# A change to a kernel

A Trainium2 kernel in Tile for eight cores. Each change is traced through the code before it is run; then its result is given, and at the end why.

## The inputs

From the reference program:

~~~python
kernel_name = 'mk_xattn_ffn_d2_seqx_r8_87b434'
~~~

The reference program's inputs, by name, type and shape, before any split over the cores:

~~~text
x: bfloat16 [32, 64, 512]
ctx_4096: bfloat16 [32, 64, 512]
L0_xattn_Wq: bfloat16 [512, 4096]
L0_xattn_bq: bfloat16 [4096]
L0_xattn_Wkv: bfloat16 [512, 2048]
L0_xattn_bkv: bfloat16 [2048]
L0_xattn_Wo: bfloat16 [4096, 512]
L0_xattn_bo: bfloat16 [512]
L0_ffn_gate_w: bfloat16 [512, 8]
L0_ffn_up_w: bfloat16 [512, 1024]
L0_ffn_down_w: bfloat16 [1024, 512]
L0_ffn_fc1_w: bfloat16 [512, 256]
L0_ffn_fc2_w: bfloat16 [256, 512]
L0_ffn_expert_w: bfloat16 [256, 256]
L0_ffn_ln_gamma: bfloat16 [512]
L0_ffn_ln_beta: bfloat16 [512]
L1_xattn_wq: bfloat16 [512, 512]
L1_xattn_wk: bfloat16 [128, 512]
L1_xattn_wv: bfloat16 [128, 512]
L1_xattn_wo: bfloat16 [512, 512]
L1_xattn_ln_w: bfloat16 [512]
L1_ffn_W_gate: bfloat16 [512, 8]
L1_ffn_b_gate: bfloat16 [8]
L1_ffn_W_e: bfloat16 [8, 512, 512]
L1_ffn_b_e: bfloat16 [8, 512]
~~~

## The kernel

This version passes the check below.

~~~python
import numpy as np
from concourse import mybir
from concourse.libnrt import PhysicalAddress, get_dma_mask_from_physical, logical_to_physical_core_id
from concourse.kernels.custom_comms.operand import DstId, remote_transfer
BF = mybir.dt.bfloat16
H16 = mybir.dt.float16
F32 = mybir.dt.float32
ALU = mybir.AluOpType
ACT = mybir.ActivationFunctionType
AX = mybir.AxisListType
POOL = mybir.EngineType.Pool
CORES = ("core_a", "core_b", "hbm")
EPS = 1e-5
def input_shard_spec():
    return {"x": (CORES, None, None), "ctx_4096": (CORES, None, None)}
def _pa(arm, rank):
    lg = arm.logical - arm.logical % 8 + rank
    return PhysicalAddress.from_phys(logical_to_physical_core_id(lg % 128, arm.node_id_4, trn_type="TRN2"))
def _mask(arm, rank):
    return get_dma_mask_from_physical(_pa(arm, rank).phys, _pa(arm, 0).phys)
def kernel(tc, ins, outs):
    nc = tc.nc
    out = outs[0].rearrange("b s d -> (b s) d").rearrange("(c t p) d -> p c t d", t=2, p=128)
    with (
        tc.sbuf_pool(name="w", bufs=1) as W,
        tc.sbuf_pool(name="big", bufs=4) as BIG,
        tc.sbuf_pool(name="kv8p", bufs=2) as KV8,
        tc.sbuf_pool(name="wo8p", bufs=4) as WO8,
        tc.sbuf_pool(name="a", bufs=1) as A,
        tc.psum_pool(name="ps", bufs=1) as P,
    ):
        _kernel(tc, nc, ins, out, W, BIG, KV8, WO8, A, P)
def _kernel(tc, nc, ins, out, W, BIG, KV8, WO8, A, P):
    nbufs = {"ac0": 1, "ac1": 1, "m0": 1, "x": 1, "m1": 2, "t0": 1, "t1": 1}
    def pst(tag, shape=(128, 512), dt=F32):
        return P.tile(list(shape), dt, name=tag, bufs=nbufs[tag])
    xf = ins["x"].rearrange("b s d -> (b s) d").rearrange("(t p) d -> p t d", p=128)
    cf = ins["ctx_4096"].rearrange("b s d -> (b s) d").rearrange("(t p) d -> p t d", p=128)
    ctx = A.tile([128, 2, 512], BF, name="ctx", tag="prep")
    xb = [A.tile([128, 512], BF, name=f"xb{t}", tag=f"res{t}") for t in range(2)]
    smk = A.tile([128, 128], BF, name="smk")
    smq = A.tile([128, 128], BF, name="smq")
    ident = A.tile([128, 128], BF, name="ident")
    ident16 = A.tile([128, 128], H16, name="ident16")
    warm = A.tile([128, 512], BF, name="warm", tag="vd")
    nc.vector.memset(smk[:], 0.0)
    nc.vector.memset(smq[:], 0.0)
    nc.vector.memset(warm[:], 0.0)
    nc.gpsimd.memset(ident[:], 0.0)
    nc.gpsimd.affine_select(out=ident[:], in_=ident[:], compare_op=ALU.not_equal, fill=1.0, base=0,
                            pattern=[[-1, 128]], channel_multiplier=1)
    nc.vector.tensor_copy(out=ident16[:], in_=ident[:])
    wkv_d = ins["L0_xattn_Wkv"].rearrange("(k p) c -> p k c", p=128)
    Wk0 = KV8.tile([128, 4, 1024], BF, name="kv8")
    Wv0 = KV8.tile([128, 4, 1024], BF, name="kv8")
    with tc.manual_schedule(engines={mybir.EngineType.SP}):
        nc.sync.dma_start(out=ctx[:], in_=cf)
        for lo, hi in ((0, 256), (256, 512), (512, 1024)):
            nc.sync.dma_start(out=Wk0[:, :, lo:hi], in_=wkv_d[:, :, lo:hi])
            if lo == 0:
                nc.sync.dma_start(out=smk[0:16, :], in_=ins["L0_xattn_bkv"].rearrange("(h d) -> h d", d=128))
        for t in range(2):
            nc.sync.dma_start(out=xb[t][:], in_=xf[:, t])
        nc.sync.dma_start(out=smq[0:32, :], in_=ins["L0_xattn_bq"].rearrange("(h d) -> h d", d=128))
        nc.sync.dma_start(out=smq[32:36, :], in_=ins["L1_xattn_ln_w"].rearrange("(h d) -> h d", d=128))
        nc.sync.dma_start(out=Wv0[:], in_=wkv_d[:, :, 1024:2048])
    wq_d = ins["L0_xattn_Wq"].rearrange("(k p) c -> p k c", p=128)
    wo_d = ins["L0_xattn_Wo"].rearrange("(h p) c -> p h c", p=128)
    Wq, Wo = [None] * 4, [None] * 4
    def ld_q(i):
        Wq[i] = BIG.tile([128, 4, 1024], BF, name="big")
        nc.sync.dma_start(out=Wq[i][:], in_=wq_d[:, :, i * 1024:(i + 1) * 1024])
    def ld_o(i):
        Wo[i] = WO8.tile([128, 8, 512], BF, name="wo8")
        nc.sync.dma_start(out=Wo[i][:], in_=wo_d[:, i * 8:(i + 1) * 8, :])
    def load(name, key, kt, cols, pool=None):
        t = pool.tile([128, kt, cols], BF, name="kv8") if pool else W.tile([128, kt, cols], BF, name=name)
        nc.sync.dma_start(out=t[:], in_=ins[key].rearrange("(k p) c -> p k c", p=128))
        return t
    def load_bc(name, ap, cols):
        t = W.tile([128, cols], BF, name=name)
        nc.sync.dma_start(out=t[:], in_=ap[:].partition_broadcast(128))
        return t
    raw8 = W.tile([128, 8, 512], BF, name="raw8", tag="raw8")
    w1 = {}
    with tc.manual_schedule(engines={mybir.EngineType.SP}):
        ld_q(0)
        ld_q(1)
        ld_o(0)
        bo = load_bc("bo", ins["L0_xattn_bo"], 512)
        ld_q(2)
        for nm, rows in (("wk", 128), ("wv", 128), ("wo", 512), ("wq", 512)):
            if rows == 128:
                t = W.tile([128, 1, 512], BF, name="raw_" + nm)
            else:
                t = raw8[:, 4 * (nm == "wo"):4 * (nm == "wo") + 4]
            nc.sync.dma_start(out=t[:, :, :], in_=ins["L1_xattn_" + nm].rearrange("(t p) c -> p t c", p=128))
            w1[nm] = t
        ld_o(1)
        ld_q(3)
        ld_o(2)
        ld_o(3)
        gate0 = load("gate0", "L0_ffn_gate_w", 4, 8)
        fc1 = load("fc1", "L0_ffn_fc1_w", 4, 256)
        up = load("up", "L0_ffn_up_w", 4, 1024, KV8)
        exw = load("exw", "L0_ffn_expert_w", 2, 256)
        fc2 = load("fc2", "L0_ffn_fc2_w", 2, 512)
        gamma = load_bc("gamma", ins["L0_ffn_ln_gamma"], 512)
        beta = load_bc("beta", ins["L0_ffn_ln_beta"], 512)
        down = load("down", "L0_ffn_down_w", 8, 512, KV8)
        bgate = load_bc("bgate", ins["L1_ffn_b_gate"], 8)
        gate1 = load("gate1", "L1_ffn_W_gate", 4, 8)
        be = W.tile([128, 8, 512], BF, name="be", tag="raw8")
        nc.sync.dma_start(out=be[:], in_=ins["L1_ffn_b_e"][:].partition_broadcast(128))
        We = []
        we_d = ins["L1_ffn_W_e"].rearrange("e (k p) h -> p e k h", p=128)
        for e2 in range(4):
            wt = BIG.tile([128, 2, 4, 512], BF, name="big")
            for e in range(2):
                nc.sync.dma_start(out=wt[:, e], in_=we_d[:, e2 * 2 + e])
            We.append(wt)
    mhalf = A.tile([128, 1], F32, name="mhalf")
    nc.vector.memset(mhalf[:], -0.5)
    mq = A.tile([128, 8], BF, name="mq")
    nc.gpsimd.memset(mq[:], 1.0)
    nc.gpsimd.affine_select(out=mq[:], in_=mq[:], compare_op=ALU.is_ge, fill=0.0, base=0,
                            pattern=[[-16, 8]], channel_multiplier=1)
    nc.gpsimd.affine_select(out=mq[:], in_=mq[:], compare_op=ALU.is_ge, fill=0.0, base=15,
                            pattern=[[16, 8]], channel_multiplier=-1)
    onesbd = A.tile([128, 4, 8, 16], BF, name="onesbd")
    nc.gpsimd.memset(onesbd[:], 0.0)
    for j in range(4):
        nc.gpsimd.memset(onesbd[0:64, j, 2 * j, :], 1.0)
        nc.gpsimd.memset(onesbd[64:128, j, 2 * j + 1, :], 1.0)
    def rstd_of(pool, src, tag, a=1.0, b=EPS):
        st = pool.tile([128, 6], F32, name="st" + tag)
        mvv = pool.tile([128, 2], F32, name="mv" + tag)
        ve = pool.tile([128, 1], F32, name="ve" + tag)
        rs = pool.tile([128, 1], F32, name="rs" + tag)
        nc.vector.bn_stats(out=st[:], in_=src)
        nc.vector.bn_aggr(out=mvv[:], in_=st[:])
        nc.vector.tensor_scalar(out=ve[:], in0=mvv[:, 1:2], scalar1=a, scalar2=b, op0=ALU.mult, op1=ALU.add)
        nc.gpsimd.tensor_tensor(out=rs[:], in0=ve[:], in1=mhalf[:], op=ALU.pow)
        return mvv[:, 0:1], rs[:]
    def norm_x(pool, src, tag, a=1.0, b=EPS):
        m, rs = rstd_of(pool, src, tag, a, b)
        xn = pool.tile([128, 512], H16, name="xn" + tag)
        nc.vector.tensor_scalar(out=xn[:], in0=src, scalar1=m, scalar2=rs, op0=ALU.subtract, op1=ALU.mult)
        return xn
    def trans(tag, src, dst, ptag, eng=None):
        tp = pst(ptag, (128, 4, 128), H16)
        for k in range(4):
            nc.tensor.transpose(tp[:, k, :], src[:, k * 128:(k + 1) * 128], ident16[:])
        nc.vector.tensor_copy(out=dst, in_=tp[:])
    cT = A.tile([128, 4, 256], BF, name="cT")
    acc = [pst("ac0"), pst("ac1")]
    kbd = A.tile([128, 4, 8, 64], BF, name="kbd")
    vbd = A.tile([128, 4, 4, 8, 16], BF, name="vbd")
    wq1T = W.tile([128, 4, 4, 128], BF, name="wq1T")
    wo1T = W.tile([128, 4, 512], BF, name="wo1T")
    xres, oTs, box = [], {}, {}
    def wo(g, t):
        for h in range(g * 4, g * 4 + 4):
            nc.tensor.matmul(acc[t][:], lhsT=oTs[g, t][:, h % 4], rhs=Wo[h // 8][:, h % 8, :],
                             start=(h == 0), stop=(h == 31))
    with tc.sbuf_pool(name="h", bufs=1, reuse_waits="tile") as Hp:
        def ht(t, shape, dt, name, bufs=1):
            return Hp.tile(list(shape), dt, name=f"{name}_{t}", bufs=bufs)
        xnT = A.tile([128, 4, 256], H16, name="xnT")
        kT = A.tile([128, 8, 256], BF, name="kT")
        v = A.tile([128, 2, 1024], BF, name="v")
        ckv = A.tile([128, 16], F32, name="ckv")
        cq = A.tile([128, 36], F32, name="cq")
        with tc.manual_schedule(engines={mybir.EngineType.PE}):
            ps = pst("m1")
            for i in range(7):
                nc.tensor.matmul(ps[:], lhsT=warm[:, 0:128], rhs=warm[:], start=True, stop=True)
            for t in range(2):
                tp = pst("t%d" % t, (128, 4, 128), BF)
                for k in range(4):
                    nc.tensor.transpose(tp[:, k, :], ctx[:, t, k * 128:(k + 1) * 128], ident[:])
                if t == 0:
                    nc.scalar.copy(out=cT[:, :, t * 128:(t + 1) * 128], in_=tp[:])
                else:
                    nc.vector.tensor_copy(out=cT[:, :, t * 128:(t + 1) * 128], in_=tp[:])
            xn = [norm_x(Hp, xb[t][:], f"_{t}") for t in range(2)]
            for g2 in range(4):
                ps = pst("m0" if g2 % 2 else "x")
                for i in range(2):
                    g = g2 * 2 + i
                    for k in range(4):
                        nc.tensor.matmul(ps[:, i * 256:(i + 1) * 256], lhsT=Wk0[:, k, g * 128:(g + 1) * 128], rhs=cT[:, k, :],
                                         start=(k == 0), stop=(k == 3))
                if g2 == 0:
                    tp = pst("m1", (128, 128), BF)
                    nc.tensor.transpose(tp[:], smk[:], ident[:])
                    nc.vector.tensor_copy(out=ckv[:], in_=tp[:, 0:16])
                for i in range(2):
                    g = g2 * 2 + i
                    nc.scalar.activation(out=kT[:, g, :], in_=ps[:, i * 256:(i + 1) * 256], func=ACT.Identity,
                                         bias=ckv[:, g:g + 1])
            tp = pst("m1", (128, 128), BF)
            nc.tensor.transpose(tp[:], smq[:], ident[:])
            nc.vector.tensor_copy(out=cq[:], in_=tp[:, 0:36])
            for i in range(4):
                t, c = i // 2, i % 2
                ps = pst("m1")
                for k in range(4):
                    nc.tensor.matmul(ps[:], lhsT=cT[:, k, t * 128:(t + 1) * 128],
                                     rhs=Wv0[:, k, c * 512:(c + 1) * 512], start=(k == 0), stop=(k == 3))
                nc.vector.tensor_copy(out=v[:, t, c * 512:(c + 1) * 512], in_=ps[:])
                if i < 2:
                    trans("0", xn[i], xnT[:, :, i * 128:(i + 1) * 128], "t%d" % i)
        for t in range(2):
            xr = A.tile([128, 512], F32, name=f"S0{t}")
            nc.gpsimd.tensor_tensor(out=xr[:], in0=xb[t][:], in1=bo[:], op=ALU.add)
            xres.append(xr)
        sc0 = 1.0 / np.sqrt(128.0)
        pns = {}
        def att_q(g, t, qtag, stag, eng):
            qT = Hp.tile([128, 2, 4, 64], BF, name="qT", bufs=3)
            ps = pst(qtag, (128, 4, 128))
            for i in range(4):
                h = g * 4 + i
                for k in range(4):
                    nc.tensor.matmul(ps[:, i], lhsT=Wq[h // 8][:, k, (h % 8) * 128:(h % 8 + 1) * 128],
                                     rhs=xnT[:, k, t * 128:(t + 1) * 128], start=(k == 0), stop=(k == 3))
            if eng == "v":
                for b in range(2):
                    nc.vector.tensor_tensor(out=qT[:, b], in0=ps[:, :, b * 64:(b + 1) * 64],
                                            in1=cq[:, g * 4:g * 4 + 4].unsqueeze(2).broadcast_to([128, 4, 64]), op=ALU.add)
            else:
                for i in range(4):
                    nc.scalar.activation(out=qT[:, :, i, :], in_=ps[:, i].rearrange("p (b l) -> p b l", b=2), func=ACT.Identity,
                                         bias=cq[:, g * 4 + i:g * 4 + i + 1])
            ps = pst(stag, (128, 2, 2, 64))
            for hp in range(2):
                for b2 in range(2):
                    b = t * 2 + b2
                    nc.tensor.matmul(ps[:, hp, b2, :], lhsT=qT[:, b2, hp * 2:hp * 2 + 2, :],
                                     rhs=kT[:, g, b * 64:(b + 1) * 64], start=True, stop=True)
            ps = ps[:].rearrange("p b c k -> p (b c) k")
            mx = Hp.tile([128, 4], F32, name="mx", bufs=3)
            sm = Hp.tile([128, 4, 64], F32, name="sm", bufs=3)
            p = Hp.tile([128, 4, 64], H16, name="p", bufs=3)
            pn = Hp.tile([128, 4, 64], H16, name="pn", bufs=3)
            sums = Hp.tile([128, 4], F32, name="sums", bufs=3)
            rc = Hp.tile([128, 4], F32, name="rc", bufs=3)
            nc.vector.reduce_max(out=mx[:], in_=ps, axis=AX.X)
            nc.vector.tensor_tensor(out=sm[:], in0=ps, in1=mx[:].unsqueeze(2).broadcast_to([128, 4, 64]), op=ALU.subtract)
            nc.scalar.activation(out=p[:], in_=sm[:], func=ACT.Exp, scale=sc0)
            nc.vector.reduce_sum(out=sums[:], in_=p[:], axis=AX.X)
            nc.vector.reciprocal(out=rc[:], in_=sums[:])
            nc.gpsimd.tensor_tensor(out=pn[:], in0=p[:], in1=rc[:].unsqueeze(2).broadcast_to([128, 4, 64]), op=ALU.mult)
            pns[g, t] = pn
        def att_o(g, t, ttag):
            pn = pns.pop((g, t))
            tp = pst(ttag, (128, 2, 128), H16)
            for i in range(2):
                nc.tensor.transpose(tp[:, i, :], pn[:, 2 * i:2 * i + 2, :], ident16[:])
            pT = Hp.tile([128, 2, 128], H16, name="pT", bufs=3)
            nc.vector.tensor_copy(out=pT[:], in_=tp[:])
            oT = oTs[g, t] = Hp.tile([128, 4, 2, 64], BF, name=f"oT{t}", bufs=4)
            po = [pst("m1", (128, 4, 64)) for _ in range(2)]
            for b2 in range(2):
                nc.tensor.matmul(po[b2][:], lhsT=v[b2 * 64:(b2 + 1) * 64, t, g * 128:(g + 1) * 128],
                                 rhs=pT[b2 * 64:(b2 + 1) * 64], start=True, stop=True)
            for b2 in range(2):
                nc.scalar.activation(out=oT[:, :, b2, :], in_=po[b2][:], func=ACT.Identity, bias=ckv[:, 8 + g:9 + g])
        wkT = W.tile([128, 4, 128], BF, name="wkT")
        wvT = W.tile([128, 4, 128], BF, name="wvT")
        k1T = A.tile([128, 4, 64], BF, name="k1T")
        vd = A.tile([128, 4, 128], BF, name="vd", tag="vd")
        def prep_kv():
            cTd = box["cTd"] = A.tile([128, 4, 4, 2, 64], BF, name="cTd", tag="prep")
            for nm, dst in (("wk", wkT), ("wv", wvT)):
                tp = pst("t1", (128, 4, 128), BF)
                for k in range(4):
                    nc.tensor.transpose(tp[:, k, :], w1[nm][:, 0, k * 128:(k + 1) * 128], ident[:])
                nc.vector.tensor_copy(out=dst[:], in_=tp[:])
            for i in range(2):
                nc.gpsimd.tensor_copy(out=cTd[:, :, :, i, :], in_=cT[:].rearrange("p k (b l) -> p k b l", b=4))
        def prep_kv2():
            ps = pst("t1")
            for k in range(4):
                nc.tensor.matmul(ps[:, 0:256], lhsT=wkT[:, k, :], rhs=cT[:, k, :], start=(k == 0), stop=(k == 3))
            nc.vector.tensor_copy(out=k1T[:], in_=ps[:, 0:256].rearrange("p (b l) -> p b l", b=4))
            for b in range(4):
                nc.gpsimd.tensor_tensor(out=kbd[:, b], in0=k1T[:, b:b + 1, :].broadcast_to([128, 8, 64]),
                                        in1=mq[:].unsqueeze(2).broadcast_to([128, 8, 64]), op=ALU.mult)
        def prep_kv3():
            ps = pst("t1")
            for b in range(4):
                for k in range(4):
                    nc.tensor.matmul(ps[:, b * 128:(b + 1) * 128], lhsT=box["cTd"][:, k, b], rhs=wvT[:, k, :], start=(k == 0), stop=(k == 3))
            nc.vector.tensor_copy(out=vd[:].rearrange("p b c -> p (b c)"), in_=ps[:])
            for b in range(4):
                nc.gpsimd.tensor_tensor(out=vbd[:, b].rearrange("p j g d -> p j (g d)"),
                                        in0=vd[:, b:b + 1].broadcast_to([128, 4, 128]),
                                        in1=onesbd[:].rearrange("p j g d -> p j (g d)"), op=ALU.mult)
        def prep_q(t):
            tp = pst("t1", (128, 4, 128), BF)
            for k in range(4):
                nc.tensor.transpose(tp[:, k, :], w1["wq"][:, t, k * 128:(k + 1) * 128], ident[:])
            for k in range(4):
                nc.vector.tensor_scalar(
                    out=wq1T[:, k, :, t * 32:(t + 1) * 32].rearrange("p r (g d) -> p g r d", g=2),
                    in0=tp[:, k, :].rearrange("p (g r d) -> p g r d", g=2, r=4),
                    scalar1=cq[:, 32 + k:33 + k], scalar2=None, op0=ALU.mult)
        def prep_o(r):
            tp = pst("t1", (128, 4, 128), BF)
            for t in range(4):
                nc.tensor.transpose(tp[:, t, :], box["wop"][:, t, r, :], ident[:])
            nc.vector.tensor_copy(out=wo1T[:, r], in_=tp[:].rearrange("p t c -> p (t c)"))
        def prep_wop():
            wop = box["wop"] = A.tile([128, 4, 4, 128], BF, name="wop", tag="prep")
            for t in range(4):
                nc.gpsimd.tensor_copy(out=wop[:, t].rearrange("p r (g d) -> p r g d", g=8),
                                      in_=w1["wo"][:, t, :].rearrange("p (g r d) -> p r g d", g=8, r=4))
        def run(units, qtags, stag, ttag, eng, extra):
            n = len(units)
            for i in range(n + 2):
                if i < n:
                    att_q(*units[i], qtags[i % len(qtags)], stag, eng)
                if 1 <= i < n + 1:
                    att_o(*units[i - 1], ttag)
                for fn in extra.get(i, ()):
                    fn()
                if i >= 2:
                    wo(*units[i - 2])
        x1, x2, x3, nT1 = [None] * 2, [None] * 2, [None] * 2, [None] * 2
        def x1_of(t):
            x1[t] = A.tile([128, 512], F32, name=f"S1{t}")
            nc.vector.tensor_tensor(out=x1[t][:], in0=acc[t][:], in1=xres[t][:], op=ALU.add)
            xn = norm_x(Hp, x1[t][:], f"_{t}")
            nT1[t] = ht(t, (128, 4, 128), H16, "nT", 2)
            trans("", xn, nT1[t][:], f"t{t}")
        def ffn(t):
            nT = nT1[t]
            x1b = A.tile([128, 512], F32, name=f"S0{t}")
            nc.gpsimd.tensor_tensor(out=x1b[:], in0=x1[t][:], in1=beta[:], op=ALU.add)
            ps = pst(f"t{t}")
            for c in range(2):
                for k in range(4):
                    nc.tensor.matmul(ps[:, c * 128:(c + 1) * 128], lhsT=fc1[:, k, c * 128:(c + 1) * 128], rhs=nT[:, k, :],
                                     start=(k == 0), stop=(k == 3))
            for k in range(4):
                nc.tensor.matmul(ps[:, 256:264], lhsT=nT[:, k, :], rhs=gate0[:, k, :], start=(k == 0), stop=(k == 3))
            lat = ht(t, (128, 2, 128), BF, "lat")
            nc.vector.tensor_copy(out=lat[:].rearrange("p a b -> p (a b)"), in_=ps[:, 0:256])
            lg = ht(t, (128, 8), F32, "lg")
            nc.vector.tensor_copy(out=lg[:], in_=ps[:, 256:264])
            hT = ht(t, (128, 8, 128), BF, "hT")
            for half in range(2):
                ps = pst(f"ac{t}" if half else f"m{t}")
                for i in range(4):
                    c = half * 4 + i
                    for k in range(4):
                        nc.tensor.matmul(ps[:, i * 128:(i + 1) * 128], lhsT=up[:, k, c * 128:(c + 1) * 128], rhs=nT[:, k, :],
                                         start=(k == 0), stop=(k == 3))
                rl = ht(t, (128, 512), BF, "m1", 4)
                nc.scalar.activation(out=rl[:], in_=ps[:], func=ACT.Relu)
                nc.vector.tensor_tensor(out=hT[:, half * 4:half * 4 + 4, :].rearrange("p a b -> p (a b)"), in0=rl[:], in1=rl[:], op=ALU.mult)
                if half == 0:
                    ps = pst(f"t{t}")
                    for c in range(2):
                        for k in range(2):
                            nc.tensor.matmul(ps[:, c * 128:(c + 1) * 128], lhsT=exw[:, k, c * 128:(c + 1) * 128], rhs=lat[:, k, :],
                                             start=(k == 0), stop=(k == 1))
                    eo = ht(t, (128, 2, 128), BF, "eo")
                    nc.scalar.copy(out=eo[:].rearrange("p a b -> p (a b)"), in_=ps[:, 0:256])
            top = ht(t, (128, 8), F32, "top")
            nc.vector.max(out=top[:], in_=lg[:])
            rw = ht(t, (128, 1), F32, "rw")
            nc.vector.tensor_tensor(out=rw[:], in0=top[:, 0:1], in1=top[:, 1:2], op=ALU.add)
            ps = pst(f"t{t}")
            for k in range(2):
                nc.tensor.matmul(ps[:], lhsT=eo[:, k, :], rhs=fc2[:, k, :], start=(k == 0), stop=(k == 1))
            routed = ht(t, (128, 512), F32, "z", 3)
            nc.scalar.activation(out=routed[:], in_=ps[:], func=ACT.Copy, scale=rw[:])
            ps = pst(f"m{t}")
            for c in range(8):
                nc.tensor.matmul(ps[:], lhsT=hT[:, c, :], rhs=down[:, c, :], start=(c == 0), stop=(c == 7))
            f = ht(t, (128, 512), F32, "f")
            nc.vector.tensor_tensor(out=f[:], in0=ps[:], in1=routed[:], op=ALU.add)
            m, rs = rstd_of(Hp, f[:], f"_{t}")
            fg = ht(t, (128, 512), F32, "z", 3)
            nc.vector.scalar_tensor_tensor(out=fg[:], in0=f[:], scalar=m, in1=gamma[:], op0=ALU.subtract, op1=ALU.mult)
            x2[t] = A.tile([128, 512], F32, name=f"S1{t}")
            nc.vector.scalar_tensor_tensor(out=x2[t][:], in0=fg[:], scalar=rs, in1=x1b[:], op0=ALU.mult, op1=ALU.add)
        def attn1(t):
            xn = norm_x(Hp, x2[t][:], f"_{t}", a=1.0 + EPS, b=EPS * EPS)
            nT = ht(t, (128, 4, 128), H16, "nT", 2)
            trans("", xn, nT[:], f"t{t}")
            q1 = ht(t, (128, 2, 4, 64), BF, "q1")
            ps = pst(f"m{t}")
            for r in range(4):
                for k in range(4):
                    nc.tensor.matmul(ps[:, r * 128:(r + 1) * 128], lhsT=wq1T[:, k, r, :], rhs=nT[:, k, :], start=(k == 0), stop=(k == 3))
            nc.scalar.copy(out=q1[:].rearrange("p b r l -> p r b l"), in_=ps[:].rearrange("p (r b l) -> p r b l", r=4, b=2))
            oT1 = ht(t, (128, 4, 2, 64), BF, "oT1")
            for b2 in range(2):
                po = pst(f"ac{t}", (128, 2, 2, 2, 64))
                for rp in range(2):
                    ps = pst(f"m{t}", (128, 8, 64))
                    nc.tensor.matmul(ps[:], lhsT=q1[:, b2, rp * 2:rp * 2 + 2, :], rhs=kbd[:, 2 * t + b2], start=True, stop=True)
                    mx = ht(t, (128, 8), F32, "mx", 2)
                    sm = ht(t, (128, 8, 64), F32, "z", 3)
                    p = ht(t, (128, 8, 64), H16, "m1", 4)
                    nc.vector.reduce_max(out=mx[:], in_=ps[:], axis=AX.X)
                    nc.vector.tensor_tensor(out=sm[:], in0=ps[:], in1=mx[:].unsqueeze(2).broadcast_to([128, 8, 64]), op=ALU.subtract)
                    nc.scalar.activation(out=p[:], in_=sm[:], func=ACT.Exp, scale=0.25)
                    tp = pst(f"t{t}", (128, 4, 128), H16)
                    for j in range(4):
                        nc.tensor.transpose(tp[:, j, :], p[:, 2 * j:2 * j + 2, :], ident16[:])
                    pT = ht(t, (128, 4, 128), H16, "m1", 4)
                    nc.scalar.copy(out=pT[:], in_=tp[:])
                    for i, mat in ((0, vbd[:, 2 * t + b2]), (1, onesbd)):
                        for j in range(4):
                            nc.tensor.matmul(po[:, i, rp], lhsT=mat[:, j], rhs=pT[:, j, :], start=(j == 0), stop=(j == 3))
                rc = ht(t, (128, 256), F32, "z", 3)
                nc.vector.reciprocal(out=rc[:], in_=po[:, 1].rearrange("p a r l -> p (a r l)"))
                nc.vector.tensor_tensor(out=oT1[:, :, b2, :], in0=po[:, 0].rearrange("p a r l -> p (a r) l"),
                                        in1=rc[:].rearrange("p (a l) -> p a l", a=4), op=ALU.mult)
            ps = pst(f"m{t}")
            for r in range(4):
                nc.tensor.matmul(ps[:], lhsT=oT1[:, r], rhs=wo1T[:, r], start=(r == 0), stop=(r == 3))
            x3[t] = A.tile([128, 512], F32, name=f"S0{t}")
            nc.vector.tensor_tensor(out=x3[t][:], in0=ps[:], in1=x2[t][:], op=ALU.add)
        res = [A.tile([128, 512], BF, name=f"res{t}", tag=f"res{t}") for t in range(2)]
        mnT, mk = [None] * 2, [None] * 2
        def moe_gate(t):
            xn = norm_x(Hp, x3[t][:], f"_{t}")
            nT = mnT[t] = ht(t, (128, 4, 128), H16, "nT", 2)
            trans("", xn, nT[:], f"t{t}")
            ps = pst(f"t{t}")
            for k in range(4):
                nc.tensor.matmul(ps[:, 0:8], lhsT=nT[:, k, :], rhs=gate1[:, k, :], start=(k == 0), stop=(k == 3))
            lg = ht(t, (128, 8), F32, "lg")
            nc.vector.tensor_tensor(out=lg[:], in0=ps[:, 0:8], in1=bgate[:], op=ALU.add)
            top = ht(t, (128, 8), F32, "top")
            nc.vector.max(out=top[:], in_=lg[:])
            mk[t] = ht(t, (128, 8), F32, "mk")
            nc.vector.tensor_scalar(out=mk[t][:], in0=lg[:], scalar1=top[:, 1:2], scalar2=0.5, op0=ALU.is_ge, op1=ALU.mult)
        def moe_full(t):
            macc = None
            for e in range(8):
                ps = pst(("m0", "x", "ac0")[e % 3])
                for k in range(4):
                    nc.tensor.matmul(ps[:], lhsT=mnT[t][:, k, :], rhs=We[e // 2][:, e % 2, k, :], start=(k == 0), stop=(k == 3))
                z = ht(t, (128, 512), F32, "z", 3)
                nc.vector.tensor_tensor(out=z[:], in0=ps[:], in1=be[:, e], op=ALU.add)
                y = ht(t, (128, 512), BF, "m1", 4)
                nc.scalar.activation(out=y[:], in_=z[:], func=ACT.Relu, scale=mk[t][:, e:e + 1])
                if macc is None:
                    macc = y
                else:
                    n = ht(t, (128, 512), BF, "m1", 4) if e < 7 else ht(t, (128, 512), F32, "f")
                    nc.gpsimd.tensor_tensor(out=n[:], in0=macc[:], in1=y[:], op=ALU.add)
                    macc = n
            nc.vector.tensor_tensor(out=res[t][:], in0=macc[:], in1=x3[t][:], op=ALU.add)
        def moe_half(t, hf):
            c = slice(hf * 256, hf * 256 + 256)
            macc = None
            for e2 in range(4):
                ps = pst(f"m{t}" if e2 % 3 else f"ac{t}", (128, 2, 256))
                for e in range(2):
                    for k in range(4):
                        nc.tensor.matmul(ps[:, e], lhsT=mnT[t][:, k, :], rhs=We[e2][:, e, k, c], start=(k == 0), stop=(k == 3))
                z = ht(t, (128, 2, 256), F32, "z", 3)
                nc.vector.tensor_tensor(out=z[:], in0=ps[:], in1=be[:, 2 * e2:2 * e2 + 2, c], op=ALU.add)
                y = ht(t, (128, 2, 256), BF, "m1", 4)
                for e in range(2):
                    nc.scalar.activation(out=y[:, e], in_=z[:, e], func=ACT.Relu, scale=mk[t][:, 2 * e2 + e:2 * e2 + e + 1])
                if macc is None:
                    macc = y
                elif e2 < 3:
                    n = ht(t, (128, 2, 256), BF, "m1", 4)
                    nc.vector.tensor_tensor(out=n[:], in0=macc[:], in1=y[:], op=ALU.add)
                    macc = n
                    if e2 == 2:
                        xs = ht(t, (128, 256), F32, "xs")
                        nc.gpsimd.tensor_tensor(out=xs[:], in0=macc[:, 0], in1=x3[t][:, c], op=ALU.add)
                        xs2 = ht(t, (128, 256), F32, "xs2")
                        nc.gpsimd.tensor_tensor(out=xs2[:], in0=macc[:, 1], in1=xs[:], op=ALU.add)
                else:
                    xs3 = ht(t, (128, 256), F32, "xs")
                    nc.vector.tensor_tensor(out=xs3[:], in0=y[:, 0], in1=xs2[:], op=ALU.add)
                    nc.vector.tensor_tensor(out=res[t][:, c], in0=y[:, 1], in1=xs3[:], op=ALU.add)
        order = "AAABAABAABA"
        cnt = {"A": 0, "B": 0}
        units = []
        for c in order:
            units.append((cnt[c], "AB".index(c)))
            cnt[c] += 1
        extra = {5: (prep_kv,), 6: (prep_kv2,), 7: (prep_kv3, prep_wop), 8: (lambda: prep_q(0), lambda: prep_q(1)),
                 9: (lambda: prep_q(2), lambda: prep_q(3)), 10: (lambda: prep_o(0), lambda: prep_o(1)),
                 11: (lambda: prep_o(2), lambda: prep_o(3))}
        run(units, ("m0", "x"), "t0", "t1", "s", extra)
        x1_of(0)
        ffn(0)
        attn1(0)
        moe_gate(0)
        run([(g, 1) for g in range(cnt["B"], 8)], ("x",), "t1", "t1", "s", {})
        x1_of(1)
        ffn(1)
        attn1(1)
        gath = [WO8.tile([128, 7, 512], BF, name="wo8"), WO8.tile([128, 2, 7, 256], BF, name="wo8")]
        for t in range(2):
            g2 = gath[t][:].rearrange("p a c -> p (a c)") if t == 0 else gath[t][:].rearrange("p a b c -> p (a b c)")
            for c in range(4):
                nc.vector.memset(g2[:, c * 896:(c + 1) * 896], 0.0)
        pid = nc.sync.partition_id()
        with tc.collective(replica_groups=[list(range(8))], shared_outs=[gath[0][:], gath[1][:]], sems=3) as cc:
            def send(i, src, dst, acq):
                for arm in tc.SwitchCoreId([POOL], n=512):
                    rank = arm.logical % 8
                    root = _pa(arm, 0)
                    if rank != 0:
                        cc.remote_dma_fused([remote_transfer(
                            dst_ids=[DstId(rid=root.rid, pnc=root.pnc)],
                            dma_engine_mask=_mask(arm, rank),
                            remote_sem=cc.sems[i].sem,
                            src=src, dst=dst(rank - 1))])
                    else:
                        cc.wait_entry_barrier(synchronizes=[acq])
                        cc.wait_inc(cc.sems[i], sum(_mask(arm, r).bit_count() for r in range(1, 8)), acquire=[acq])
            moe_full(0)
            send(0, res[0][:], lambda r: gath[0][:, r], gath[0][:])
            nc.sync.dma_start(out=out[:, 0, 0], in_=res[0][:], cond=(pid == 0))
            nc.sync.dma_start(out=out[:, 1:8, 0], in_=gath[0][:], cond=(pid == 0))
            moe_gate(1)
            for hf in range(2):
                c = slice(hf * 256, hf * 256 + 256)
                moe_half(1, hf)
                send(1 + hf, res[1][:, c], lambda r: gath[1][:, hf, r], gath[1][:, hf])
                nc.sync.dma_start(out=out[:, 0, 1, c], in_=res[1][:, c], cond=(pid == 0))
                nc.sync.dma_start(out=out[:, 1:8, 1, c], in_=gath[1][:, hf], cond=(pid == 0))
~~~

## The check

Each version is built for the chip and then run in the instruction-level simulator with its race detector on. The run must end, and the outputs must be finite and agree with the reference within bounds. A version can fail by a data race, a semaphore race, a deadlock, NaN or inf, wrong values, a read of memory that it has not written, or a refusal by the build. The simulator fills memory that was never written with NaN and refuses most reads of bytes that still belong to an earlier tile. Tile gives a tile its slot at its first write; tiles of one tag take their slots in the order in which the code first writes them, while other ready work may be reordered; a deadlock over slots is found when the kernel is built.

## Change 1, to the kernel above

~~~diff
--- before.py
+++ after.py
@@ -49,7 +49,6 @@
     nc.gpsimd.memset(ident[:], 0.0)
     nc.gpsimd.affine_select(out=ident[:], in_=ident[:], compare_op=ALU.not_equal, fill=1.0, base=0,
                             pattern=[[-1, 128]], channel_multiplier=1)
-    nc.vector.tensor_copy(out=ident16[:], in_=ident[:])
     wkv_d = ins["L0_xattn_Wkv"].rearrange("(k p) c -> p k c", p=128)
     Wk0 = KV8.tile([128, 4, 1024], BF, name="kv8")
     Wv0 = KV8.tile([128, 4, 1024], BF, name="kv8")
@@ -89,13 +88,6 @@
         ld_o(0)
         bo = load_bc("bo", ins["L0_xattn_bo"], 512)
         ld_q(2)
-        for nm, rows in (("wk", 128), ("wv", 128), ("wo", 512), ("wq", 512)):
-            if rows == 128:
-                t = W.tile([128, 1, 512], BF, name="raw_" + nm)
-            else:
-                t = raw8[:, 4 * (nm == "wo"):4 * (nm == "wo") + 4]
-            nc.sync.dma_start(out=t[:, :, :], in_=ins["L1_xattn_" + nm].rearrange("(t p) c -> p t c", p=128))
-            w1[nm] = t
         ld_o(1)
         ld_q(3)
         ld_o(2)
@@ -108,6 +100,13 @@
         gamma = load_bc("gamma", ins["L0_ffn_ln_gamma"], 512)
         beta = load_bc("beta", ins["L0_ffn_ln_beta"], 512)
         down = load("down", "L0_ffn_down_w", 8, 512, KV8)
+        for nm, rows in (("wk", 128), ("wv", 128), ("wo", 512), ("wq", 512)):
+            if rows == 128:
+                t = W.tile([128, 1, 512], BF, name="raw_" + nm)
+            else:
+                t = raw8[:, 4 * (nm == "wo"):4 * (nm == "wo") + 4]
+            nc.sync.dma_start(out=t[:, :, :], in_=ins["L1_xattn_" + nm].rearrange("(t p) c -> p t c", p=128))
+            w1[nm] = t
         bgate = load_bc("bgate", ins["L1_ffn_b_gate"], 8)
         gate1 = load("gate1", "L1_ffn_W_gate", 4, 8)
         be = W.tile([128, 8, 512], BF, name="be", tag="raw8")
@@ -171,7 +170,8 @@
         v = A.tile([128, 2, 1024], BF, name="v")
         ckv = A.tile([128, 16], F32, name="ckv")
         cq = A.tile([128, 36], F32, name="cq")
-        with tc.manual_schedule(engines={mybir.EngineType.PE}):
+        with tc.manual_schedule(engines={mybir.EngineType.PE, mybir.EngineType.DVE}):
+            nc.vector.tensor_copy(out=ident16[:], in_=ident[:])
             ps = pst("m1")
             for i in range(7):
                 nc.tensor.matmul(ps[:], lhsT=warm[:, 0:128], rhs=warm[:], start=True, stop=True)
@@ -183,7 +183,10 @@
                     nc.scalar.copy(out=cT[:, :, t * 128:(t + 1) * 128], in_=tp[:])
                 else:
                     nc.vector.tensor_copy(out=cT[:, :, t * 128:(t + 1) * 128], in_=tp[:])
-            xn = [norm_x(Hp, xb[t][:], f"_{t}") for t in range(2)]
+            tp = pst("m1", (128, 128), BF)
+            nc.tensor.transpose(tp[:], smk[:], ident[:])
+            nc.vector.tensor_copy(out=ckv[:], in_=tp[:, 0:16])
+            xn = [None] * 2
             for g2 in range(4):
                 ps = pst("m0" if g2 % 2 else "x")
                 for i in range(2):
@@ -191,17 +194,17 @@
                     for k in range(4):
                         nc.tensor.matmul(ps[:, i * 256:(i + 1) * 256], lhsT=Wk0[:, k, g * 128:(g + 1) * 128], rhs=cT[:, k, :],
                                          start=(k == 0), stop=(k == 3))
-                if g2 == 0:
-                    tp = pst("m1", (128, 128), BF)
-                    nc.tensor.transpose(tp[:], smk[:], ident[:])
-                    nc.vector.tensor_copy(out=ckv[:], in_=tp[:, 0:16])
                 for i in range(2):
                     g = g2 * 2 + i
                     nc.scalar.activation(out=kT[:, g, :], in_=ps[:, i * 256:(i + 1) * 256], func=ACT.Identity,
                                          bias=ckv[:, g:g + 1])
+                if g2 < 2:
+                    xn[g2] = norm_x(Hp, xb[g2][:], f"_{g2}")
             tp = pst("m1", (128, 128), BF)
             nc.tensor.transpose(tp[:], smq[:], ident[:])
             nc.vector.tensor_copy(out=cq[:], in_=tp[:, 0:36])
+            for t in range(2):
+                trans("0", xn[t], xnT[:, :, t * 128:(t + 1) * 128], "t%d" % t)
             for i in range(4):
                 t, c = i // 2, i % 2
                 ps = pst("m1")
@@ -209,8 +212,6 @@
                     nc.tensor.matmul(ps[:], lhsT=cT[:, k, t * 128:(t + 1) * 128],
                                      rhs=Wv0[:, k, c * 512:(c + 1) * 512], start=(k == 0), stop=(k == 3))
                 nc.vector.tensor_copy(out=v[:, t, c * 512:(c + 1) * 512], in_=ps[:])
-                if i < 2:
-                    trans("0", xn[i], xnT[:, :, i * 128:(i + 1) * 128], "t%d" % i)
         for t in range(2):
             xr = A.tile([128, 512], F32, name=f"S0{t}")
             nc.gpsimd.tensor_tensor(out=xr[:], in0=xb[t][:], in1=bo[:], op=ALU.add)
@@ -400,28 +401,31 @@
             nc.scalar.copy(out=q1[:].rearrange("p b r l -> p r b l"), in_=ps[:].rearrange("p (r b l) -> p r b l", r=4, b=2))
             oT1 = ht(t, (128, 4, 2, 64), BF, "oT1")
             for b2 in range(2):
-                po = pst(f"ac{t}", (128, 2, 2, 2, 64))
+                po = pst(f"ac{t}", (128, 4, 64))
                 for rp in range(2):
                     ps = pst(f"m{t}", (128, 8, 64))
                     nc.tensor.matmul(ps[:], lhsT=q1[:, b2, rp * 2:rp * 2 + 2, :], rhs=kbd[:, 2 * t + b2], start=True, stop=True)
                     mx = ht(t, (128, 8), F32, "mx", 2)
                     sm = ht(t, (128, 8, 64), F32, "z", 3)
                     p = ht(t, (128, 8, 64), H16, "m1", 4)
+                    pn = ht(t, (128, 8, 64), H16, "m1", 4)
+                    su = ht(t, (128, 8), F32, "su", 2)
+                    rc = ht(t, (128, 8), F32, "rc", 2)
                     nc.vector.reduce_max(out=mx[:], in_=ps[:], axis=AX.X)
                     nc.vector.tensor_tensor(out=sm[:], in0=ps[:], in1=mx[:].unsqueeze(2).broadcast_to([128, 8, 64]), op=ALU.subtract)
                     nc.scalar.activation(out=p[:], in_=sm[:], func=ACT.Exp, scale=0.25)
+                    nc.vector.reduce_sum(out=su[:], in_=p[:], axis=AX.X)
+                    nc.vector.reciprocal(out=rc[:], in_=su[:])
+                    eng = nc.vector if t == 1 and b2 + rp == 2 else nc.gpsimd
+                    eng.tensor_tensor(out=pn[:], in0=p[:], in1=rc[:].unsqueeze(2).broadcast_to([128, 8, 64]), op=ALU.mult)
                     tp = pst(f"t{t}", (128, 4, 128), H16)
                     for j in range(4):
-                        nc.tensor.transpose(tp[:, j, :], p[:, 2 * j:2 * j + 2, :], ident16[:])
+                        nc.tensor.transpose(tp[:, j, :], pn[:, 2 * j:2 * j + 2, :], ident16[:])
                     pT = ht(t, (128, 4, 128), H16, "m1", 4)
                     nc.scalar.copy(out=pT[:], in_=tp[:])
-                    for i, mat in ((0, vbd[:, 2 * t + b2]), (1, onesbd)):
-                        for j in range(4):
-                            nc.tensor.matmul(po[:, i, rp], lhsT=mat[:, j], rhs=pT[:, j, :], start=(j == 0), stop=(j == 3))
-                rc = ht(t, (128, 256), F32, "z", 3)
-                nc.vector.reciprocal(out=rc[:], in_=po[:, 1].rearrange("p a r l -> p (a r l)"))
-                nc.vector.tensor_tensor(out=oT1[:, :, b2, :], in0=po[:, 0].rearrange("p a r l -> p (a r) l"),
-                                        in1=rc[:].rearrange("p (a l) -> p a l", a=4), op=ALU.mult)
+                    for j in range(4):
+                        nc.tensor.matmul(po[:, rp * 2:rp * 2 + 2, :], lhsT=vbd[:, 2 * t + b2, j], rhs=pT[:, j, :], start=(j == 0), stop=(j == 3))
+                nc.scalar.copy(out=oT1[:, :, b2, :], in_=po[:])
             ps = pst(f"m{t}")
             for r in range(4):
                 nc.tensor.matmul(ps[:], lhsT=oT1[:, r], rhs=wo1T[:, r], start=(r == 0), stop=(r == 3))
@@ -487,21 +491,21 @@
                     xs3 = ht(t, (128, 256), F32, "xs")
                     nc.vector.tensor_tensor(out=xs3[:], in0=y[:, 0], in1=xs2[:], op=ALU.add)
                     nc.vector.tensor_tensor(out=res[t][:, c], in0=y[:, 1], in1=xs3[:], op=ALU.add)
-        order = "AAABAABAABA"
+        order = "AAAABAAAA"
         cnt = {"A": 0, "B": 0}
         units = []
         for c in order:
             units.append((cnt[c], "AB".index(c)))
             cnt[c] += 1
-        extra = {5: (prep_kv,), 6: (prep_kv2,), 7: (prep_kv3, prep_wop), 8: (lambda: prep_q(0), lambda: prep_q(1)),
-                 9: (lambda: prep_q(2), lambda: prep_q(3)), 10: (lambda: prep_o(0), lambda: prep_o(1)),
-                 11: (lambda: prep_o(2), lambda: prep_o(3))}
-        run(units, ("m0", "x"), "t0", "t1", "s", extra)
+        run(units, ("m0", "x"), "t0", "t1", "s", {})
         x1_of(0)
         ffn(0)
         attn1(0)
         moe_gate(0)
-        run([(g, 1) for g in range(cnt["B"], 8)], ("x",), "t1", "t1", "s", {})
+        extra = {1: (prep_kv,), 2: (prep_kv2,), 3: (prep_kv3, prep_wop), 4: (lambda: prep_q(0), lambda: prep_q(1)),
+                 5: (lambda: prep_q(2), lambda: prep_q(3)), 6: (lambda: prep_o(0), lambda: prep_o(1)),
+                 7: (lambda: prep_o(2), lambda: prep_o(3))}
+        run([(g, 1) for g in range(cnt["B"], 8)], ("x",), "t1", "t1", "s", extra)
         x1_of(1)
         ffn(1)
         attn1(1)
~~~

### Trace

1. Hunks, in order.
 - The `ident16` copy leaves the preamble and becomes the first line of a `manual_schedule` that now covers PE and DVE.
 - The raw `wk`/`wv`/`wo`/`wq` loads move behind `down` on SP (tags `raw_wk`, `raw_wv`, `raw8`).
 - In the PE/DVE block, the `smk` transpose (PSUM `m1`) moves ahead of the K projections, `norm_x` moves inside the `g2` loop, and both `trans("0", ...)` calls move ahead of the V projections.
 - `attn1` normalises `p` before the transpose: new tiles `pn` (tag `m1_t`, 4 slots), `su` and `rc` (2 slots each). `po` shrinks to `(128, 4, 64)`, and ScalarE evacuates it.
 - `order` becomes `"AAAABAAAA"`. The first `run` gets `{}`, and the `prep_*` calls go to the second `run`.

2. `ident16`. Its readers are `trans`, `att_o` and `attn1`, all issued after the new copy line. `ident` is written by the two gpsimd instructions above it. DVE is held in code order, and this copy waits only on gpsimd, so nothing loops back.

3. Can fixed PE and DVE order cycle? PE runs 7 warm matmuls, the `ctx` transposes into `t0` and `t1`, then the `smk` transpose into `m1`. DVE runs the `ident16` copy, the `cT` copy for t=1, the `ckv` copy, then (after g2=0 and g2=1) the two norms. The norms go out to gpsimd for `pow` with `mhalf`, whose memset is traced earlier. On PE, g2=2 reuses `x`, freed by ScalarE's `kT` activations of g2=0, which need only `ckv`. The `smq` transpose, the two `trans` and the V matmuls follow in the same order on both engines. `m1` has 2 slots: warm, `smk`, `smq`, then four V tiles, each freed by a DVE copy that comes before the next need. Every edge points forward.

4. SP order. `kv8` has 2 slots: `Wk0`, `Wv0`, `up`, `down`. `down` waits for the V matmuls, which need nothing queued after it. The raw loads come next, then `bgate`, `gate1`, then `be`, which shares tag `raw8` and waits for the last reads of `raw8`. Those reads are `prep_q` and `prep_wop`, now in the second run. That run needs `Wq`, `Wo`, `v`, `kT`, all loaded ahead of `be`. `be` is first read in `moe_full(0)`, after that run. `We` in `big` waits for `Wq`, freed by the same run. `gate1`, needed by `moe_gate(0)`, is queued ahead of `be`. The queue drains, provided the prep work itself runs.

5. The new units. `"AAAABAAAA"` gives A eight units (g 0 to 7) and B one (g 0). The first run has n=9, so i goes 0 to 10 and each unit gets `att_q`, `att_o`, `wo`. `wo` for (0,1) opens `acc[1]` with h=0 in bank `ac1`. The second run is `range(1, 8)`, n=7, i from 0 to 8; extra keys 1 to 7 all fire, and h=31 closes `acc[1]`. In between, `ffn(0)` and `attn1(0)` use `ac0`, `m0`, `t0`; bank `ac1` is untouched, so its partial sum survives.

6. `attn1` numerics and shapes. `p` is `[128, 8, 64]`; `reduce_sum` over X gives `[128, 8]`, the reciprocal is broadcast, and `pn` is their product. The gpsimd multiply has both inputs and output in SBUF, so the rule that GpSimd never touches PSUM is kept. Each row of `pn` sums to 1 per group, replacing the earlier division by the `onesbd` product. `po` is 4×64 fp32 = 1024 bytes, inside one 2 KiB bank. The rp=0 group closes before rp=1 starts; the Trainium skill's PSUM page says a `first_mm` clears bits over the bank but not data, so rp=0's finished 512 bytes stay. `oT1[:, :, b2, :]` is `[128, 4, 64]` and matches `po`.

7. Slots of tag `m1_t`: per rp, `p`, `pn`, `pT` take 3 of 4. The next rp's `pn` reuses the slot of the first rp's `p`, whose readers (`reduce_sum` and the multiply) precede it. `su` and `rc` have 2 slots and short lives. No growth of note: two 32-byte tiles with two slots for each t.

8. The moved prep calls. Question: does each operand of `attn1(0)` have a writer ahead of it? The new sequence is
 `run(units, ("m0", "x"), "t0", "t1", "s", {})`, `x1_of(0)`, `ffn(0)`, `attn1(0)`, `moe_gate(0)`, and only then `run([(g, 1) ...], ..., extra)`.
 In the first run `extra.get(i, ())` is empty for every i from 0 to 10, so no prep function runs.

9. Operands of `attn1(0)`:
 - `lhsT=wq1T[:, k, r, :]`: the only writer is the `tensor_scalar` in `prep_q`, now at i=4 and 5 of the second run.
 - `rhs=kbd[:, 2 * t + b2]`: written only in `prep_kv2`, i=2 of the second run.
 - `lhsT=vbd[:, 2 * t + b2, j]`: written only in `prep_kv3`, i=3.
 - `rhs=wo1T[:, r]`: written only in `prep_o`, i=6 and 7.
 No memset initialises any of the four; their `tile` lines only name them. In the earlier version keys 5 to 11 of the first run filled them before `attn1(0)`.

10. Could Tile move the writers ahead? Dependences come from the access history in code order: a read traced before a write makes the later write wait for that read. The `wq1T` write in `prep_q` therefore follows the matmul of `attn1(0)`, instead of feeding it. `kbd`, `vbd` and `wo1T` behave alike. No RAW edge exists for t=0, and reordering of ready work cannot invent one. `attn1(1)` comes after the second run and does get written tiles.

11. The form of the failure. First in code order is the q matmul of `attn1(0)`, with r=0, k=0, reading `wq1T[:, 0, 0, :]` before any write. A tile gets its slot at its first write, so this read has no written bytes behind it, whether it is caught as a read of an unplaced tile or as unwritten SBUF. NaN in q1 would only be a consequence. If the builder turned the missing slot into a wait it could show as a deadlock; the printed lines do not settle how it reports that.

12. Remaining places. `box["cTd"]` and `box["wop"]` are set before their readers within the second run. `wkT` and `wvT` are written at i=1 and read at i=2 and 3. The `x1_of(1)` and collective lines are unchanged.

13. Weighing: the schedules, slots, banks and new arithmetic hold. The one certain fault, on every schedule, is that `attn1(0)` reads `wq1T`, then `kbd`, `vbd`, `wo1T`, before any instruction writes them. The forecast is a failure by reading memory that was never written, with a deadlock or a build refusal as the less likely forms.

Verdict before the run: it reads memory that it has not written, or goes out of bounds (chance of passing: 3 in 100).

### Result

The version read memory that it had not written, or went out of bounds.

~~~text
concourse.bass_interp.WorkerFailure: Worker process crashed during simulation: 1 (exit code 1), 2 (exit code 1), 3 (exit code 1), 4 (exit code 1), 5 (exit code 1), 6 (exit code 1), 7 (exit code 1), 8 (exit code 1)
Worker 1 raised RuntimeError: Attempt to read data for sbuf tensor wq1T_225 (id: 49) accessed memory that's uninitialized
(The other workers' errors are in this exception's `raised`, and on stderr.)
~~~

## Trying a fix

Step 9 found this fault: worker 1's `wq1T_225 (id: 49)` is its `wq1T`, read by `attn1(0)` before `prep_q` writes it. `kbd`, `vbd` and `wo1T` share the slip. Moving `attn1(0)` and `moe_gate(0)` behind the second run mends all four and keeps the delayed preparation.

~~~diff
--- before.py
+++ after.py
@@ -501,10 +501,10 @@
         x1_of(0)
         ffn(0)
-        attn1(0)
-        moe_gate(0)
         extra = {1: (prep_kv,), 2: (prep_kv2,), 3: (prep_kv3, prep_wop), 4: (lambda: prep_q(0), lambda: prep_q(1)),
                  5: (lambda: prep_q(2), lambda: prep_q(3)), 6: (lambda: prep_o(0), lambda: prep_o(1)),
                  7: (lambda: prep_o(2), lambda: prep_o(3))}
         run([(g, 1) for g in range(cnt["B"], 8)], ("x",), "t1", "t1", "s", extra)
+        attn1(0)
+        moe_gate(0)
         x1_of(1)
         ffn(1)
~~~

Keys 1 to 7 all fire in the second run, so every prepared operand has a writer before `attn1(0)`. That run needs nothing from `attn1(0)`, and `gate1` is queued ahead of `be`, so no slot cycle appears. The `S00`, `nT_0` and PSUM tags keep their order of use. The remaining risk is a second fault in the new softmax or the fixed PE and DVE order, which the early read could have hidden; both recount cleanly. Chance of passing: 90 in 100.

The patched version passed the check.

The pass confirms that `attn1(0)` now finds its operands written. The patch cures the fault: it adds only true dependences. No run tested each moved hunk alone, and the patched version was not run on a chip. Given up is the traced place of `attn1(0)` and `moe_gate(0)` ahead of the second run. By the code, keys 4 to 10 of the first run would serve too, at the cost of the later preparation; no run tried that.

## Why change 1 failed

Tile takes read and write order from the order of the traced code, so a writer must be traced before its reader; a later write waits for the read instead of feeding it. The message shows only what followed here, a read of `wq1T` before any write; it does not state the rule. In the kernel before change 1, keys 5 to 11 of the first `run` protected these reads. The fault is real on a chip too, since by the code `attn1(0)` would multiply by whatever those bytes held; this was not run.

The trace in hindsight. The forecast was right, and by the right cause. Steps 8 and 9 decided it, and step 10 rightly denied that scheduling could repair it.

Step 3 is false for one tile if its list is read whole: "warm, smk, smq, then four V tiles, each freed by a DVE copy". The PSUM tile of the warm-up has no reader at all; only the seven matmuls write it, so its slot needs no DVE copy. The conclusion of no cycle is unaffected, and the patched version built and passed. Step 4 is loose in saying that `Wq`, `Wo`, `v` and `kT` are "all loaded ahead of `be`": only `Wq` and `Wo` are loaded, while `v` and `kT` are computed, from weights whose loads are queued ahead of `be`, so its conclusion stands.

Step 11 left the form open, a deadlock included; the result settles it: the build finished and simulation stopped on the tile that step 11 puts first. The later reads that steps 9 and 13 list do not appear in the one worker's error that is printed.

To carry over. When the calls that write a tile are moved to a later place in the code, directly or through a schedule table, list every consumer call between the old and new places and check that each tile it reads is still written earlier in code order.
